# A change to a kernel

A Trainium2 kernel in raw Bass. Each change is traced through the code before it is run; then its result is given, and at the end why.

## The kernel

This version passes the check below. Parts that the changes do not touch are left out, as marked.

~~~python
from contextlib import ExitStack
import math
import numpy as np
import concourse.bass as bass
from concourse import mybir
F32 = mybir.dt.float32
F16 = mybir.dt.float16
ALU = mybir.AluOpType
ACT = mybir.ActivationFunctionType
X = mybir.AxisListType.X
C = 128
P = 128
HW = 32
WS, SS = 8, 4
N = WS * WS
T = HW * HW
NP = T // P
NH, HD = 16, 8
# ... lines 19 to 24 left out
FC = F // P
# ... lines 26 to 28 left out
TG = 512
NR = 2 * 16 * T // TG + NE - 1
RJ = 33
class Signal:
    def __init__(self, sem, per, by=1):
        self.sem, self.per, self.by = sem, per, by
    def at(self, turn, n):
        return turn * (self.per * self.by) + n * self.by
def window_constants():
# ... lines 38 to 44 left out
    img = np.zeros((HW, HW), np.float32)
# ... lines 46 to 53 left out
    for kind in range(4):
        wy, half = (3 if kind >= 2 else 0), kind % 2
        for i in range(4):
            keys[:, i, kind, i, :] = -1.0
        for w in range(2):
# ... lines 59 to 61 left out
            if len(regions) > 1:
                for r, value in enumerate(regions):
                    queries[:, kind, :, 4 + 4 * w + r] = 10.0 * np.tile(m == value, 2)[:, None]
                    keys[:, 4 + 4 * w + r, kind, 2 * w:2 * w + 2, :] = 10.0 * (m == value)
    return rel, queries.reshape(P, 4, P), keys.reshape(P, 4, 4, N), y, x
def build(nc, NB, A, out):
    _, _, _, KY, KX = window_constants()
    with ExitStack() as ctx:
        def sb(name, shape, dt=F32):
            return ctx.enter_context(nc.sbuf_tensor(name, shape, dt))
# ... lines 72 to 79 left out
        def signal(name, per, by=1):
# ... lines 81 to 85 left out
        def apart(eng):
            eng.sem_inc(s_apart, 1)
        def banks(i, n):
            return psum[:, 512 * i:512 * (i + n)]
        def bank(i):
            return banks(i, 1)
        ident = sb("ident", [P, P])
# ... lines 93 to 117 left out
        def phase_setup(c1, W):
            with ExitStack() as c2:
                def sb(name, shape, dt=F32):
                    return c2.enter_context(nc.sbuf_tensor(name, shape, dt))
# ... lines 122 to 124 left out
                wqkT = keep("wqkT", [P, 3 * C])
                projT = keep("projT", [P, C])
                g1, be1, g2, be2 = (keep(n, [P, C]) for n in ("g1", "be1", "g2", "be2"))
# ... lines 128 to 136 left out
                mx2 = keep("mx2", [P, 4, P], F16)
# ... lines 138 to 170 left out
                with nc.Block() as block:
                    @block.sync
                    def _(sp):
                        for dst, name in loads:
                            sp.dma_start(dst[:], A[name]).then_inc(s_load, 16)
                        sp.dma_start(cm[:, 0, :], A["convT"]).then_inc(s_load, 16)
                        sp.dma_start(cm[:, 1, :], A["convmask"]).then_inc(s_load, 16)
                        sp.dma_start(cm[:, 2, :], A["wvT"]).then_inc(s_load, 16)
                        sp.dma_start(stage[:], A["w1"]).then_inc(s_w, 16)
                        sp.wait_ge(s_wdone, 2)
                        sp.dma_start(stage[:], A["w2"]).then_inc(s_w, 16)
# ... lines 182 to 198 left out
                    def _(ac):
# ... lines 200 to 209 left out
                        ac.activation(wvc[:], bank(3)[:, 0:C], ACT.Copy).then_inc(s_ac, 1)
                        ac.wait_ge(s_ac, 4)
                        for k in range(2):
                            half = slice(64 * k, 64 * k + 64)
# ... lines 214 to 217 left out
                    def _(ve):
# ... lines 219 to 223 left out
                        ve.tensor_tensor(projb[:], projb[:], bank(5)[:, 0:C], ALU.add).then_inc(s_ve, 1)
# ... lines 225 to 230 left out
                        for dst, src, at, w in ((qb2, qb, 0, 2 * C), (pb2, projb, 2 * C, C), (fb2, f2b, 3 * C, C)):
                            ve.tensor_copy(b16[:, at:at + w], src[0:64, :]).then_inc(s_ve, 1)
                            ve.tensor_copy(dst[0:1, :], src[0:1, :]).then_inc(s_ve, 1)
                            n += 2
                            ve.wait_ge(s_ve, n)
                            ve.tensor_tensor(dst[32:33, :], src[32:33, :], b16[32:33, at:at + w], ALU.subtract).then_inc(s_ve, 1)
# ... lines 237 to 243 left out
                        for which, (hi, lo) in enumerate(((w1hi, w1lo), (w2hi, w2lo))):
                            ve.wait_ge(s_w, 16 * which + 16)
                            src = stage[:]
                            hi2 = hi[:].rearrange("p a b -> p (a b)") if not which else hi[:].rearrange("p a b c -> p (a b c)")
                            lo2 = lo[:].rearrange("p a b -> p (a b)") if not which else lo[:].rearrange("p a b c -> p (a b c)")
                            ve.tensor_scalar(hi2, src, WSCALE, None, ALU.mult).then_inc(s_wdone, 1)
# ... lines 250 to 255 left out
                    def _(pe):
# ... lines 257 to 259 left out
                        for m in range(N):
                            ky, kx = int(KY[m]), int(KX[m])
                            for half in range(2):
                                for c in range(2):
                                    w = relx[:, 7 - kx + 4 * c, 7 - ky:15 - ky, :].rearrange("q a b -> q (a b)")
                                    i = pe.matmul(bank(1 + m // 32)[64 * half + 32 * c:64 * half + 32 * c + 32,
                                                                    (m % 32) * NH:(m % 32 + 1) * NH],
                                                  w, cpw2[:], start=True, stop=True)
                        i.then_inc(s_pe, 1)
                        pe.wait_ge(s_ve, 2)
                        pe.matmul(bank(4)[:, 0:C], cm[:, 0, :], wout[:], start=True, stop=True)
                        pe.matmul(bank(5)[:, 0:C], vbcol[:], projT[:], start=True, stop=True).then_inc(s_pe, 2)
                        pe.wait_ge(s_ve, 4)
                        pe.matmul(bank(3)[:, 0:C], cm[:, 2, :], cm[:, 3, :], start=True, stop=True).then_inc(s_pe, 1)
        def phase_attention(c1, W):
            BF16 = mybir.dt.bfloat16
            def sb(name, shape, dt=F32):
# ... lines 277 to 284 stand in the diff
            lg = sb("lg", [P, 4 * NH])
            rsq = sb("rsq", [P, 2, 4 * NH])
            kT = sb("kT", [P, 2, 2, P])
            qm = sb("qm", [P, 2, 2, 2, 2, 2, N])
            mT = sb("mT", [P, 2, P], F16)
            pT = sb("pT", [P, 2, 4, 2, 2 * N])
            rs = sb("rs", [P, NH])
            on = sb("on", [P, 2, C])
            onT = sb("onT", [P, 2, P])
            h1 = sb("h1", [P, 2, C])
# ... lines 295 to 314 stand in the diff
                def __init__(self, b, p):
                    if isinstance(b, int):
                        b, p = b + p // NP, p % NP
# ... lines 318 to 324 stand in the diff
                    return Pair(self.b, self.p + d)
                def __sub__(self, d):
                    return self + -d
                def kind(self):
                    return (2 if self.p >= 6 else 0) + self.odd
            def met(eng, s, q, n=1):
                if q.real():
                    eng.wait_ge(s.sem, (s.per * s.by) * NP * q.b + s.by * (s.per * q.p + n))
            def unit(eng, s, q, n=1):
                if q.real():
                    eng.wait_ge(s.sem, (s.per * s.by) * (NP // 2) * q.b + s.by * (s.per * q.u + n))
# ... lines 336 to 342 stand in the diff
            def pieces(q, dram):
                img = dram[q.b].rearrange("(y x) c -> y x c", y=HW)
                wy = q.p // 2
                for w in range(2):
                    for ch in range(2):
                        x0 = (WS * (2 * (q.p % 2) + w) + 4 * ch + SS) % HW
                        q0 = 64 * w + 32 * ch
                        if wy < 3:
                            yield q0, 32, img[8 * wy + SS:8 * wy + SS + 8, x0:x0 + 4, :]
                        else:
# ... lines 353 to 381 stand in the diff
                @block.gpsimd
                def _(gp):
                    def beat(s):
# ... lines 385 to 392 stand in the diff
                            e = bias[:, 0:2].unsqueeze(2).to_broadcast([P, 2, 2, 2 * N])
                            gp.tensor_tensor(p, p, e, ALU.mult).then_inc(pe_ok.sem, 1)
                        q = s - 2
                        if q.real():
                            k = q.p % 4
                            met(gp, mv_ok, q)
                            apart(gp)
                            gp.tensor_tensor(rstd[:, k:k + 1], mv[:, k, 1:2], eps[:, 0:1], ALU.add).then_inc(ve_ok.sem, 1)
                            met(gp, ve_ok, q)
                            gp.tensor_tensor(rstd[:, k:k + 1], rstd[:, k:k + 1], nhalf[:, 0:1], ALU.pow)\
                                .then_inc(rstd_ok.sem, 1)
                            met(gp, rstd_ok, q)
                            met(gp, xb_ok, q)
                            met(gp, h_ok, q)
# ... lines 407 to 413 stand in the diff
                    def masked(q, g):
                        if q.real():
                            ac.activation(qm[:, q.u % 2, :, g % 2, :, g // 2, :],
                                          bank(4)[:, 0:2 * P].rearrange("p (a w t) -> p a w t", a=2, w=2), ACT.Copy, scale=msk[:, g:g + 1]).then_inc(qm_ok.sem, 1)
                    def turned_out(q):
                        if q.real():
                            met(ac, onT_ps, q)
                            met(ac, pj_ps, q - 2)
                            ac.activation(onT[:, q.odd, :], bank(6)[:, 0:P], ACT.Copy).then_inc(onT_ok.sem, 1)
                    def turned_maxima(q):
                        if q.real():
                            met(ac, mT_ps, q)
                            met(ac, t_ps, q - 2)
                            ac.activation(mT[:, q.odd, :], bank(7)[:, 448:512].bitcast(F16), ACT.Copy).then_inc(mT_ok.sem, 1)
# ... lines 428 to 434 left out
                    def even(s):
                        q = s + 2
                        if q.real():
                            unit(ac, tr_ps, q)
                            met(ac, t_ps, q - 3)
                            ac.activation(kT[:, q.u % 2].rearrange("p a t -> p (a t)"), bank(4)[:, 2 * P:4 * P], ACT.Copy)\
                                .then_inc(kT_ok.sem, 1)
                        turned_out(s - 2)
                        masked(q, 0)
                        masked(q, 1)
                        turned_maxima(s + 1)
# ... lines 446 to 457 stand in the diff
                        if q.real():
                            unit(ac, newton, q)
                            unit(ac, qn_ok, q - 2)
                            ac.activation(lg[:], nrm[:], ACT.Ln).then_inc(ln_ok.sem, 1)
                            unit(ac, ln_ok, q)
                            ac.activation(rsq[:, 0, :], lg[:], ACT.Exp, scale=-0.5).then_inc(seed_ok.sem, 1)
                        turned_maxima(s + 1)
                        q = s + 5
                        if q.real():
                            unit(ac, qk_ps, q)
                            unit(ac, tr_ps, q - 4)
                            ac.activation(qk[:, q.u % 2].rearrange("p a k c -> p (a k c)"), bank(4), ACT.Copy)\
                                .then_inc(qk_ok.sem, 1)
                        exponential(s)
                        if q.real():
                            unit(ac, qk_ok, q)
# ... lines 474 to 485 stand in the diff
                @block.vector
                def _(ve):
                    def beat(s):
                        q = s - 2
                        if q.real():
                            met(ve, o_ps, q)
                            ve.reciprocal(rs[:], heads_out[:, :, HD]).then_inc(rs_ok.sem, 1)
                            met(ve, rs_ok, q)
# ... lines 494 to 511 stand in the diff
                        y0, t = rsq[:, 0, :], rsq[:, 1, :]
                        q = s + 4
                        if not s.odd and q.real():
                            unit(ve, sq_ok, q)
                            ve.tensor_reduce(nrm[:], sq[:].rearrange("q (h d) -> q h d", d=HD), X, ALU.add)\
                                .then_inc(ss_ok.sem, 1)
                            unit(ve, ss_ok, q)
                            done(q, ve.tensor_scalar(nrm[:], nrm[:], 1e-24, None, ALU.max), 1)
                        q = s + 3
                        if s.odd and q.real():
                            unit(ve, seed_ok, q)
                            done(q, ve.tensor_tensor(t, y0, y0, ALU.mult), 2)
                            done(q, ve.scalar_tensor_tensor(out=t, in0=t, scalar=-0.5, in1=nrm[:], op0=ALU.mult, op1=ALU.mult), 3)
                            done(q, ve.scalar_tensor_tensor(out=y0, in0=t, scalar=1.5, in1=y0, op0=ALU.add, op1=ALU.mult), 4)
                            q3 = qk[:, q.u % 2].rearrange("p a k (h d) -> p (a k h) d", d=HD)
                            ve.tensor_tensor(q3, q3, y0.unsqueeze(2).to_broadcast([P, 4 * NH, HD]), ALU.mult)\
                                .then_inc(qn_ok.sem, 1)
# ... lines 529 to 543 left out
                def _(pe):
# ... lines 545 to 547 left out
                    def half(w):
                        return slice(64 * w, 64 * w + 64)
                    def scores(q):
# ... lines 551 to 560 left out
                        i.then_inc(s_ps.sem, 1)
# ... lines 562 to 577 left out
                    def sums(q):
# ... lines 579 to 583 left out
                        for j in range(4):
                            for g in range(2):
                                for w in range(2):
                                    h = 2 * j + g
                                    i = pe.matmul(bank(7)[half(w), 2 * (HD + 1) * h:2 * (HD + 1) * (h + 1)],
                                                  pT[:, q.odd, j, w, N * g:N * g + N],
                                                  vd[:, q.u, 2 * q.odd + w, h].rearrange("p k d -> p (k d)"), start=True, stop=True)
                        i.then_inc(o_ps.sem, 1)
                    def out_first(q):
                        if q.real():
                            met(pe, on_ok, q)
                            met(pe, h_ok, q - 1)
                            pe.transpose(bank(6)[:, 0:P], on[:, q.odd, :], ident[:]).then_inc(onT_ps.sem, 1)
# ... lines 597 to 600 left out
                            pe.matmul(bank(6)[:, P:2 * P], ones16[0:64, :], pb2[:], start=False, stop=True)\
                                .then_inc(pj_ps.sem, 1)
                    def even(s):
                        q = s + 2
                        if q.real():
                            unit(pe, qn_ok, q)
                            unit(pe, qk_ok, q + 2)
                            for k in range(2):
                                for a in range(2):
                                    i = pe.transpose(bank(4)[:, P * (2 * k + a):P * (2 * k + a) + P], qk[:, q.u % 2, a, k, :],
# ... lines 611 to 642 stand in the diff
                        if s.odd:
                            odd(s)
                        else:
                            even(s)
                        project(s - 2)
                        q = s + 1
                        if q.real():
                            met(pe, mx_ok, q)
                            met(pe, mT_ok, q - 1)
                            met(pe, on_ok, q - 3)
                            pe.transpose(bank(7)[:, 448:512].bitcast(F16), mx2[:, q.kind(), :], ident16[:]).then_inc(mT_ps.sem, 1)
# ... lines 654 to 659 left out
        def phase_mlp(W):
            TURNS = NB // 2
            assert NB % 2 == 0
            with ExitStack() as c1:
                def sb(name, shape, dt=F32):
                    return c1.enter_context(nc.sbuf_tensor(name, shape, dt))
# ... lines 666 to 674 left out
                x_in = [signal(f"f_x_in{k}", 1, 16) for k in range(4)]
                stored = [signal(f"f_stored{k}", 1, 16) for k in range(4)]
                tr_ps, hi_ok, lo_ok, ve_ok, rstd_ok, xb_ok = (
# ... lines 678 to 684 left out
                    def real(self):
                        return not isinstance(self.g, int) or 0 <= self.g < TURNS
# ... lines 687 to 693 left out
                def met(eng, s, q, n=1):
                    if q.real():
                        eng.wait_ge(s.sem, (s.per * s.by * 4) * q.g + s.by * (s.per * q.k + n))
                def chunk(eng, s, q, f):
                    met(eng, s, q + f // FC, f % FC + 1)
                def landed(eng, q):
                    if q.real():
                        eng.wait_ge(x_in[q.k].sem, 16 * (q.g + 1))
# ... lines 702 to 711 left out
                with nc.Block() as block:
                    @block.sync
                    def _(sp):
                        def load(q):
                            if q.real():
                                p = q - 4
                                if p.real():
                                    sp.wait_ge(stored[p.k].sem, 16 * (p.g + 1))
                                    apart(sp)
                                sp.dma_start(xm[:, q.k], q.rows(x1d)).then_inc(x_in[q.k].sem, 16)
                        load(Group(0, 0))
                        def group(s):
                            load(s + 2)
                            q = s - 1
                            if q.real():
                                met(sp, x_ok, q, 4)
                                apart(sp)
                                sp.dma_start(q.rows(mid), xm[:, q.k]).then_inc(stored[q.k].sem, 16)
                        groups(sp, group)
                        for k in range(4):
                            sp.wait_ge(stored[k].sem, 16 * TURNS)
                    @block.gpsimd
                    def _(gp):
                        def group(s):
                            if s.real():
# ... lines 737 to 739 left out
                                gp.tensor_tensor(xm[:, s.k], xm[:, s.k], be2[:].unsqueeze(1).to_broadcast([P, 4, C]), ALU.add)\
                                    .then_inc(xb_ok.sem, 1)
                            q = s - 1
                            if q.real():
                                met(gp, mv_ok, q, 4)
                                apart(gp)
                                gp.tensor_tensor(rstd[:], mv[:, :, 1], eps[:, 0:4], ALU.add).then_inc(ve_ok.sem, 1)
# ... lines 747 to 751 left out
                    def _(ac):
                        def group(s):
                            for f in range(FC):
# ... lines 755 to 760 left out
                                if f == 1 and q.real():
                                    met(ac, tr_ps, q)
                                    met(ac, h_ps, q - 2, 4)
                                    ac.activation(xh[:, q.r, :], bank(q.r), ACT.Copy).then_inc(hi_ok.sem, 1)
# ... lines 765 to 804 left out
                    def _(pe):
                        def turn(q):
                            if q.real():
# ... lines 808 to 811 left out
                                i.then_inc(tr_ps.sem, 1)
# ... lines 813 to 842 left out
        def phase_landmarks(lnT, klA, xA, xTA, yA, stR, stC):
            assert NB % 2 == 0
            TURNS = NB // 2
            with ExitStack() as c1:
                def sb(name, shape, dt=F32):
                    return c1.enter_context(nc.sbuf_tensor(name, shape, dt))
# ... lines 849 to 869 left out
                var_ok, rstd_ok, lnT_ok, kl_ps, s2_ps, d2_ok, e2_ok, m2_ok, x_ok, xT_ps, xT_ok, xkeep_ok = (
                    signal("l_" + k, 1) for k in ("var_ok rstd_ok lnT_ok kl_ps s2_ps d2_ok e2_ok m2_ok x_ok xT_ps xT_ok "
                                                  "xkeep_ok").split())
                lt_ps, lt_ok, kT_ps, kT_ok, v_ps, v_ok, bar_ok, r2_ok = (
# ... lines 874 to 883 left out
                    def real(self):
                        return not isinstance(self.g, int) or 0 <= self.g < TURNS
# ... lines 886 to 891 left out
                def met(eng, s, q, n=1):
                    if q.real():
                        eng.wait_ge(s.sem, (s.per * s.by * 8) * q.g + s.by * (s.per * q.k + n))
                def known(eng, s, q, n=1):
                    if q.real():
                        eng.wait_ge(s.sem, (s.per * s.by * 2) * q.g + s.by * (s.per * q.odd + n))
# ... lines 898 to 909 left out
                with nc.Block() as block:
                    @block.sync
                    def _(sp):
                        sp.dma_start(t_in[:], mid[0].rearrange("(t p) c -> p t c", p=P)).then_inc(t_land.sem, 16)
                        with sp.Fori(1, NB) as b:
                            sp.wait_ge(lt_ps.sem, lt_ps.at(b, 0))
# ... lines 916 to 933 left out
                    def _(ac):
                        def step(j):
# ... lines 936 to 950 left out
                            if stage == 0 and x.real():
                                known(ac, lnT_ok, x - 4)
                                known(ac, v_ps, x - 4, 2)
                                for u in range(2):
                                    known(ac, lt_ps, x, u + 1)
                                    ac.activation(lt[:, 512 * u:512 * u + 512], bank(7), ACT.Copy).then_inc(lt_ok.sem, 1)
                            if stage in (1, 2) and x.real():
# ... lines 958 to 960 left out
                                ac.activation(kT[x.odd][:, 512 * u:512 * u + 512], bank(7), ACT.Copy).then_inc(kT_ok.sem, 1)
                            if stage == 1 and y.real():
                                known(ac, xT_ps, y)
                                ac.activation(xTA[:, y.image(), :], bank(7)[0:LM, :], ACT.Copy).then_inc(xT_ok.sem, 1)
                        steps(ac, step)
                    @block.vector
                    def _(ve):
                        def step(j):
# ... lines 969 to 980 left out
                            if stage == 3 and x.real():
# ... lines 982 to 984 left out
                                ve.tensor_reduce(m2[:], s2, X, ALU.max).then_inc(m2_ok.sem, 1)
# ... lines 986 to 989 left out
                            if q.real():
                                met(ve, s3_ps, q)
                                ve.tensor_reduce(m3[:, q.h:q.h + 1], banks(2 * (q.k % 2), 2), X, ALU.max).then_inc(m3_ok.sem, 1)
# ... lines 993 to 1006 left out
                            if stage == 0 and y.real():
                                known(ve, e2_ok, y)
                                ve.tensor_reduce(r2[:], e2[:], X, ALU.add).then_inc(r2_ok.sem, 1)
# ... lines 1010 to 1025 left out
                            if stage == 2 and z.real():
# ... lines 1027 to 1034 left out
                                ve.tensor_scalar(rstd[:], mv[:, :, 1], 1e-5, None, ALU.add).then_inc(var_ok.sem, 1)
# ... lines 1036 to 1049 left out
                    def _(pe):
                        def step(j):
# ... lines 1052 to 1060 left out
                            def values(u):
# ... lines 1062 to 1064 left out
                                i.then_inc(v_ps.sem, 1)
# ... lines 1066 to 1107 left out
                            if stage == 1 and y.real():
# ... lines 1109 to 1114 left out
                                i.then_inc(xT_ps.sem, 1)
# ... lines 1116 to 1133 left out
        def phase_pinv(xA, xTA, yA, zA, stR, stC):
            G = min(4, NB)
            with ExitStack() as c1:
                def sb(name, shape, dt=F32):
                    return c1.enter_context(nc.sbuf_tensor(name, shape, dt))
# ... lines 1139 to 1153 left out
                xt_in, x_in, y_in = signal("p_xt_in", G), signal("p_x_in", G), signal("p_y_in", G)
# ... lines 1155 to 1170 left out
                with nc.Block() as block:
                    @block.sync
                    def _(sp):
                        sp.dma_start(i64[:, 0, :], A["i64"]).then_inc(s_i, 16)
                    @block.gpsimd
                    def _(gp):
                        def group(g):
                            for i in range(G):
                                if not first(g):
                                    gp.wait_ge(z_ok.sem, z_ok.at(g - 1, i + 1))
                                gp.tensor_copy(ay[:, i, :, LM:LM + AD],
                                               yA[:, g * G + i, :].rearrange("p (h d) -> p h d", h=4)).then_inc(y_in.sem, 1)
                                gp.tensor_copy(xs[:, i, :], xA[:, g * G + i, :]).then_inc(x_in.sem, 1)
                        groups(gp, group)
                    @block.scalar
                    def _(ac):
                        def bring(g):
                            for i in range(G):
                                if not first(g):
                                    ac.wait_ge(prod.sem, prod.at(g - 1, i + 1))
                                ac.activation(xts[:, i, :], xTA[:, g * G + i, :], ACT.Copy).then_inc(xt_in.sem, 1)
# ... lines 1192 to 1197 left out
                    def _(ve):
# ... lines 1199 to 1203 left out
                        ve.tensor_reduce(mxs[:, 0:1], stR[:].rearrange("p b h -> p (b h)"), X, ALU.max).then_inc(s_m, 1)
# ... lines 1205 to 1252 left out
                    def _(pe):
# ... lines 1254 to 1259 left out
                        def group(g):
# ... lines 1261 to 1266 left out
                            half = lambda k: slice(64 * k, 64 * k + 64)
# ... lines 1268 to 1299 left out
        def phase_mix(lnT, klA, zA, posA, wts):
            assert NB % 2 == 0
            TURNS = NB // 2
            with ExitStack() as c1:
                def sb(name, shape, dt=F32):
                    return c1.enter_context(nc.sbuf_tensor(name, shape, dt))
# ... lines 1306 to 1353 left out
                stored = signal("m_stored", 1, 16)
# ... lines 1355 to 1365 left out
                s_ps, mx_ok, d_ok, e_ok, eT_ps, eT_ok, o_ps, r_ok, on_ok, onT_ps, onT_ok, w_ps, t2_ok, st_ok = (
# ... lines 1367 to 1374 left out
                    def real(self):
                        return not isinstance(self.g, int) or 0 <= self.g < TURNS
# ... lines 1377 to 1382 left out
                def met(eng, s, q):
                    if q.real():
                        eng.wait_ge(s.sem, (s.by * 16) * q.g + s.by * (q.k + 1))
# ... lines 1386 to 1401 left out
                with nc.Block() as block:
# ... lines 1403 to 1534 left out
                    def _(ve):
# ... lines 1536 to 1562 left out
                        def gate_logits(y):
                            known(ve, lg_ps, y)
                            ve.tensor_tensor(lg[:], bank(1)[:, 0:NP * NE].rearrange("p (t e) -> p t e", e=NE),
                                             gb[:].unsqueeze(1).to_broadcast([P, NP, NE]), ALU.add).then_inc(gate.sem, 1)
                            known(ve, gate, y, 1)
                            ve.tensor_reduce(lm[:], lg[:], X, ALU.max).then_inc(gate.sem, 1)
# ... lines 1569 to 1571 left out
                        def gate_compare(y):
                            known(ve, ex_ok, y)
                            ve.tensor_reduce(lm[:], lg[:], X, ALU.add).then_inc(gate.sem, 1)
# ... lines 1575 to 1587 left out
                        def gate_choose(y):
# ... lines 1589 to 1594 left out
                            ve.tensor_tensor(flat(gt), flat(gt), flat(eq), ALU.add).then_inc(gate.sem, 1)
                            known(ve, gate, y, 10)
                            ve.tensor_reduce(rank[:].rearrange("p t e -> p (t e)"), gt[:].rearrange("p t a b -> p (t a) b"),
                                             X, ALU.add).then_inc(gate.sem, 1)
# ... lines 1599 to 1612 left out
                        def positions(w):
                            known(ve, pos_ps, w)
                            ve.tensor_tensor(pb[:], bank(6)[:, 256:256 + NP * NE].rearrange("p (t e) -> p t e", e=NE),
                                             ebase[:].unsqueeze(1).to_broadcast([P, NP, NE]), ALU.add).then_inc(pos.sem, 1)
                            ve.tensor_reduce(red[:], mk16[:].rearrange("p t e -> p e t"), X, ALU.add).then_inc(pos.sem, 1)
# ... lines 1618 to 1623 left out
                            ve.tensor_tensor(run16[:], run16[:], red[:], ALU.add).then_inc(run_ok.sem, 1)
                            known(ve, pos, w, 3)
                            ve.tensor_reduce(posf[:].rearrange("p k t -> p (k t)"), prod[:].rearrange("p k t e -> p (k t) e"),
                                             X, ALU.add).then_inc(pos.sem, 1)
                            old = w - 2 * NP
                            if old.real():
                                ve.wait_ge(sent[w.odd].sem, sent[w.odd].at(old.g + 1, 0))
# ... lines 1631 to 1633 left out
                        def step(j):
# ... lines 1635 to 1650 left out
                            if j.t == 0 and y.real():
# ... lines 1652 to 1656 left out
                                ve.tensor_scalar(rstd[:], mv[:, :, 1], 1e-5, None, ALU.add).then_inc(var_ok.sem, 1)
# ... lines 1658 to 1667 left out
                            if j.t == 5 and y.real():
# ... lines 1669 to 1671 left out
                                ve.tensor_tensor(x16[:, y.image(), T:2 * T], xf[:], xh[:], ALU.subtract).then_inc(lo_ok.sem, 1)
# ... lines 1673 to 1678 left out
                    def _(pe):
                        pe.wait_ge(m_load, 16 * len(LOADS))
                        def step(j):
# ... lines 1682 to 1690 left out
                            if q.real():
# ... lines 1692 to 1694 left out
                                pe.matmul(bank(2 + q.r), qT[q.odd][:, q.t * P:(q.t + 1) * P],
                                          klm[q.odd][:].rearrange("p h l -> p (h l)"), start=True, stop=True)\
                                    .then_inc(s_ps.sem, 1)
                            q = j - 1
                            if q.real():
                                met(pe, on_ok, q)
                                met(pe, t2_ok, q - 1)
                                pe.transpose(bank(0)[:, 0:P], on[:, q.r, :], ident[:]).then_inc(onT_ps.sem, 1)
# ... lines 1703 to 1718 left out
                            if j.t == 1 and w.real():
# ... lines 1720 to 1725 left out
                                at = bank(6)[:, 256:256 + NP * NE]
# ... lines 1727 to 1772 left out
        def phase_experts(lnT, posA, wts):
            NRC = NR * FC
            NQ = 2 * NB
            NC = NRC + NQ * 2 * FC
            with ExitStack() as c1:
                def sb(name, shape, dt=F32):
                    return c1.enter_context(nc.sbuf_tensor(name, shape, dt))
# ... lines 1780 to 1803 left out
                cnt_ps, slot_ps, tab_ps, zero_ok, pad_ok, tab_ok = (
                    sem("e_" + k) for k in "cnt_ps slot_ps tab_ps zero_ok pad_ok tab_ok".split())
# ... lines 1806 to 1810 left out
                h_ps, g_ok, hi_a, hi_v, lo_ok, y_ps = (sem("e_" + k) for k in "h_ps g_ok hi_a hi_v lo_ok y_ps".split())
# ... lines 1812 to 1831 left out
                with nc.Block() as block:
                    @block.sync
                    def _(sp):
# ... lines 1835 to 1839 left out
                        for e in range(NE):
                            at = sp.value_load(pad[0:1, e:e + 1], min_val=0, max_val=NE * RJ * TG)
                            sp.dma_start(xv(at), zero[:]).then_inc(filled, 16)
                        sp.wait_ge(filled, 16 * (NE + 1))
                        sp.wait_ge(tab_ok, 2)
                        def load(s):
                            f = sp.value_load(tab[0:1, 1, s:s + 1], min_val=0, max_val=NE * RJ)
                            if s >= 3:
                                sp.wait_ge(h_ps, FC * (s - 2))
                            sp.dma_start_transpose(xt[:, s % 3], xs[bass.ds(f * TG, TG), :]).then_inc(xt_in[s % 3], 16)
# ... lines 1850 to 1910 left out
                    def _(ve):
# ... lines 1912 to 1916 left out
                        ve.tensor_tensor(pad[:], cnt[0:1, :], ebase[0:1, :], ALU.add).then_inc(pad_ok, 1)
# ... lines 1918 to 1921 left out
                        ve.tensor_reduce(cp[:], es[:], X, ALU.add).then_inc(prep, 1)
# ... lines 1923 to 1937 left out
                        ve.tensor_scalar(tab[:, 1, :], bank(7)[0:1, 0:NR], float(NE * RJ), None, ALU.add).then_inc(tab_ok, 1)
# ... lines 1939 to 1942 left out
                        ve.tensor_reduce(nt[:], more[:], X, ALU.add).then_inc(nt_ok, 1)
                        ve.wait_ge(nt_ok, 2)
                        ve.tensor_scalar(step_at[:], nt[:], float(TG), -float(RJ * TG), ALU.mult, ALU.add).then_inc(nt_ok, 1)
                        ve.wait_ge(nt_ok, 3)
                        def packed(e):
# ... lines 1948 to 1957 left out
                            ve.tensor_tensor(posY[:], posY[:] if e > 1 else pos, off[:], ALU.add).then_inc(idx_ok, 1)
# ... lines 1959 to 1964 left out
                        def shared_sum(q):
# ... lines 1966 to 1968 left out
                            ve.scalar_tensor_tensor(out=a, in0=bank(4 + (NR + q) % 2), scalar=1.0 / WSCALE, in1=a,
                                                    op0=ALU.mult, op1=ALU.add).then_inc(sum_ok, 1)
                        def routed_sum(q, t):
                            if t == 0:
                                ve.wait_ge(got_in[q % 2], 16 * 8 * (q // 2 + 1))
                            for k in range(2):
# ... lines 1975 to 1977 left out
                                ve.scalar_tensor_tensor(out=a, in0=got[:, q % 2, k, t, :], scalar=wts[:, q // 2, i:i + 1],
                                                        in1=a, op0=ALU.mult, op1=ALU.add).then_inc(sum_ok, 1)
                        for c in range(NC):
# ... lines 1981 to 1997 left out
                            else:
                                q, at = (c - NRC) // (2 * FC), (c - NRC) % (2 * FC)
# ... lines 2000 to 2093 left out
        posA = sb("posA", [P, NB, 2 * NP])
        wts = sb("wts", [P, NB, 2 * NP])
# ... lines 2096 to 2098 left out
def host_arrays(inp):
    rel, queries, keys, _, _ = window_constants()
    f = lambda a: np.ascontiguousarray(a)
    rows = lambda a, *s: f(np.broadcast_to(np.reshape(a, (1, *s)), (P, *s)))
    I = {k: np.asarray(v) for k, v in inp.items()}
    L0 = lambda k: I["L0_conv_" + k]
    w1 = np.concatenate([I["L1_ffn_sw1"], I["L1_ffn_rw1"]])
    w2 = np.concatenate([I["L1_ffn_sw2"], I["L1_ffn_rw2"]])
    bb = np.concatenate([I["L1_ffn_sb1"], I["L1_ffn_rb1"]])
    kernel_w = I["L1_attn_conv_w"][:, 0]
    hh, cc = np.meshgrid(np.arange(AH), np.arange(AD), indexing="ij")
    hh, cc = hh.reshape(-1), cc.reshape(-1)
    convT = kernel_w[hh[None, :] - hh[:, None] + 16, cc[None, :] % 2, cc[:, None]]
# ... lines 2112 to 2117 stand in the diff
    rid16 = np.zeros((P, 4), np.float16)
    for k in range(2):
        e = p // 32 + 4 * k
        esel[p, k, e] = 1.0
        rid16[:, k] = e + 2
        rid16[:, 2 + k] = RJ * e + tile_of - RJ * NE
    rconst = np.concatenate([np.repeat((TG * tile_of)[:, None], 2, 1), esel.reshape(P, 2 * NE),
                             np.broadcast_to(np.arange(NR), (P, NR)),
                             np.broadcast_to(TG * np.arange(32), (P, 32))], axis=1).astype(np.float32)
# ... lines 2127 to 2133 stand in the diff
        "i64": i64, "tri": rows(np.tril(np.ones((NE, NE), np.float32), -1), NE, NE), "wqkv2": f(wqkv2), "wvT": f(wqkv2[:, 2 * C:].T), "wout": f(I["L1_attn_Wout"]),
        "bout": rows(I["L1_attn_bout"], C), "gw": f(I["L1_ffn_gate_w"].T), "gb": rows(I["L1_ffn_gate_b"], NE),
        "b2r": f(I["L1_ffn_rb2"]), "b2s": rows(I["L1_ffn_sb2"], 2, C), "headmask": headmask,
        "b1": f(bb.reshape(NX, FC, P).transpose(2, 0, 1)), "convT": f(convT), "convmask": convmask,
        "w1": f(w1.transpose(2, 0, 1)).reshape(P, NX * F),
        "w2": f(w2.reshape(NX, C, FC, P).transpose(3, 0, 2, 1)).reshape(P, NX * F),
        "wqkT": f(np.concatenate([L0("qkv_w")[:2 * C], L0("qkv_w")[2 * C:].reshape(NH // 2, 2, HD, C).swapaxes(0, 1).reshape(C, C)]).T), "qb": rows(np.concatenate([L0("q_bias"), np.zeros_like(L0("q_bias"))]), 2 * C),
        "projT": f(L0("proj_w").T), "projb": rows(L0("proj_b"), C),
        "vbcol": f(np.broadcast_to(L0("v_bias")[:, None], (C, P))),
        "g1": rows(L0("norm1_g"), C), "be1": rows(L0("norm1_b"), C),
        "g2": rows(L0("norm2_g"), C), "be2": rows(L0("norm2_b"), C),
        "f1T": f(L0("fc1_w").T), "f1b": f(L0("fc1_b").reshape(FC, P).T),
        "f2T": f(L0("fc2_w").T.reshape(FC, P, C).transpose(1, 0, 2)), "f2b": rows(L0("fc2_b"), C),
        "ls": f(L0("logit_scale").reshape(NH)[p // HD][:, None]), "cpw1": f(L0("cpb_w1").T), "cpb1": f(L0("cpb_b1")[:, None]),
        "cpw2": f(L0("cpb_w2").T), "rel": rel, "mx2": queries, "selk": keys,
        "headcol": f((p[:, None] // HD % 4 == np.arange(4)).astype(np.float32)),
    }
def kernel(**inputs):
# ... lines 2152 to 2155 left out
    A = {k[3:]: nc.dram_tensor(k, a.shape, mybir.dt.from_np(a.dtype), kind="ExternalInput").ap()
         for k, a in arrays.items()}
    NB = arrays["in_x"].shape[0]
# ... lines 2159 to 2162 left out
~~~

## The check

Each version is built for the chip and then run in the instruction-level simulator with its race detector on. The run must end, and the outputs must be finite and agree with the reference within bounds. A version can fail by a data race, a semaphore race, a deadlock, NaN or inf, wrong values, a read of memory that it has not written, or a refusal by the build. The simulator fills memory that was never written with NaN and refuses most reads of bytes that still belong to an earlier tile. The race detector takes semaphore waits and drains, with what follows from them, as order. Queue order serves between TensorE's matmuls and transposes, except in the row-tile case below; on another engine it does not order a compute instruction's write after an earlier compute instruction's read, whatever the distance. It also counts as data races, when nothing orders them, two engines on one PSUM bank and 32-partition quadrant, reads included; two matmuls from different row tiles of one tiling mode into one bank and quadrant; and two Pool instructions in which different Q7 cores both read or both write the same 16 partitions, the cores being counted from each operand's start partition. A wait on an engine's compute instruction covers its earlier compute instructions. Most reads of SBUF or PSUM bytes last written under another tensor's name are refused, padding included.

## Change 1, to the kernel above

~~~diff
--- before.py
+++ after.py
@@ -277,8 +277,8 @@
                 return c1.enter_context(nc.sbuf_tensor(name, shape, dt))
             wqkT, projT, g1, be1, qb2, pb2, msk, eps, mx2, selk, rpbx, vd = (
                 W[k] for k in "wqkT projT g1 be1 qb2 pb2 msk eps mx2 selk rpbx vd".split())
-            xw = sb("xw", [P, NP, C])
-            xT = sb("xT", [P, 2, 4, N])
+            xw = sb("xw", [P, 2, NP, C])
+            xT = sb("xT", [P, 2, 2 * NP, N])
             qk = sb("qk", [P, 2, 2, 2, C])
             sq = sb("sq", [P, 4 * C])
             nrm = sb("nrm", [P, 4 * NH])
@@ -295,20 +295,20 @@
             st = sb("st", [P, 4, 6])
             mv = sb("mv", [P, 4, 2])
             rstd = sb("rstd", [P, 4])
-            x1 = sb("x1", [P, NP, C])
+            x1 = sb("x1", [P, 2, NP, C])
             beside = psum[:, 0:4 * 512].rearrange("q (j c) -> q j c", j=4)
             heads, turned = beside[:, :, 0:256], beside[:, :, 256:512]
             bias = rpbx[:].rearrange("p (j g) n -> p j (g n)", j=4)
             heads_out = bank(7)[:, 0:NH * (HD + 1)].rearrange("q (h d) -> q h d", d=HD + 1)
             psig = lambda name, per=1, by=1: signal("w_" + name, per, by)
-            x_in = [psig(f"x_in{p}", 1, 16) for p in range(NP)]
+            x_in = [psig(f"x_in{r}", 2, 16) for r in range(2)]
             stored = [psig(f"stored{p}", 1, 16) for p in range(NP)]
             (s_ps, mx_ok, mT_ps, mT_ok, t_ps, pe_ok, o_ps, pd_ok, rs_ok, on_ok, onT_ps, onT_ok, v_ps, v_ok, pj_ps, st_ok, mv_ok, h_ok, ve_ok, rstd_ok,
              xb_ok, x1_ok, hr_ok) = (psig(k) for k in (
                  "s_ps mx_ok mT_ps mT_ok t_ps pe_ok o_ps pd_ok rs_ok on_ok onT_ps onT_ok v_ps v_ok pj_ps st_ok mv_ok h_ok ve_ok rstd_ok "
                  "xb_ok x1_ok hr_ok").split())
-            xT_ps, xT_ok, qk_ps, qk_ok, sq_ok, ss_ok, ln_ok, seed_ok, qn_ok, tr_ps, kT_ok = (
-                psig(k) for k in "xT_ps xT_ok qk_ps qk_ok sq_ok ss_ok ln_ok seed_ok qn_ok tr_ps kT_ok".split())
+            qk_ps, qk_ok, sq_ok, ss_ok, ln_ok, seed_ok, qn_ok, tr_ps, kT_ok = (
+                psig(k) for k in "qk_ps qk_ok sq_ok ss_ok ln_ok seed_ok qn_ok tr_ps kT_ok".split())
             pr_ok = psig("pr_ok", 2)
             qm_ok, newton = psig("qm_ok", 4), psig("newton", 4)
             class Pair:
@@ -318,7 +318,7 @@
                     else:
                         b, p = (b + p // NP if p // NP else b), p % NP
                     self.b, self.p = b, p
-                    self.u, self.odd = p // 2, p % 2
+                    self.u, self.odd, self.r = p // 2, p % 2, b % 2
                 def real(self):
                     return not isinstance(self.b, int) or 0 <= self.b < NB
                 def __add__(self, d):
@@ -336,7 +336,7 @@
             PIECES = [4] * 6 + [8] * 2
             def landed(eng, q):
                 if q.real():
-                    eng.wait_ge(x_in[q.p].sem, 16 * PIECES[q.p] * (q.b + 1))
+                    eng.wait_ge(x_in[q.r].sem, x_in[q.r].at(q.b // 2 + 1, 0))
             def written(eng, q):
                 if q.real():
                     eng.wait_ge(stored[q.p].sem, 16 * PIECES[q.p] * (q.b + 1))
@@ -353,29 +353,30 @@
                             yield q0, 16, img[28:32, x0:x0 + 4, :]
                             yield q0 + 16, 16, img[0:4, x0:x0 + 4, :]
             def beats(eng, body):
-                for s in range(-6, NP * NB + 4):
+                for s in range(-5, NP * NB + 4):
                     body(Pair(0, s))
             with nc.Block() as block:
                 @block.sync
                 def _(sp):
-                    def load(q):
-                        if q.real():
-                            met(sp, xb_ok, q - 8)
-                            apart(sp)
-                            unit(sp, xT_ps, q - 8)
-                            apart(sp)
-                            for q0, n, src in pieces(q, A["x"]):
-                                sp.dma_start(xw[q0:q0 + n, q.p, :], src).then_inc(x_in[q.p].sem, 16)
-                    for p in range(4):
-                        load(Pair(0, p))
+                    def load(b):
+                        met(sp, xb_ok, Pair(b - 2, 7))
+                        unit(sp, v_ps, Pair(b - 2, 6))
+                        unit(sp, qk_ps, Pair(b - 2, 6))
+                        apart(sp)
+                        sp.dma_start(xT[:, b % 2], A["xT"][b]).then_inc(x_in[b % 2].sem, 16)
+                        sp.dma_start(xw[:, b % 2], A["x"][b]).then_inc(x_in[b % 2].sem, 16)
+                    load(0)
+                    load(1)
                     def beat(s):
-                        load(s + 10)
+                        n = s + 12
+                        if n.p == 0 and n.real() and n.b >= 2:
+                            load(n.b)
                         q = s - 2
                         if q.real():
                             met(sp, x1_ok, q)
                             apart(sp)
                             for q0, n, dst in pieces(q, x1d):
-                                sp.dma_start(dst, x1[q0:q0 + n, q.p, :]).then_inc(stored[q.p].sem, 16)
+                                sp.dma_start(dst, x1[q0:q0 + n, q.r, q.p, :]).then_inc(stored[q.p].sem, 16)
                     beats(sp, beat)
                     for p in range(NP):
                         written(sp, Pair(NB - 1, p))
@@ -385,8 +386,8 @@
                         q = s + 4
                         if q.real():
                             landed(gp, q)
-                            written(gp, q - 8)
-                            gp.tensor_tensor(x1[:, q.p, :], xw[:, q.p, :], be1[:], ALU.add).then_inc(xb_ok.sem, 1)
+                            written(gp, q - 16)
+                            gp.tensor_tensor(x1[:, q.r, q.p, :], xw[:, q.r, q.p, :], be1[:], ALU.add).then_inc(xb_ok.sem, 1)
                         if s.real():
                             met(gp, pr_ok, s)
                             p = pT[:, s.odd, 0:2]
@@ -407,7 +408,7 @@
                             apart(gp)
                             gp.tensor_tensor(h1[:, q.odd, :], h1[:, q.odd, :], rstd[:, k:k + 1].to_broadcast([P, C]), ALU.mult)                                .then_inc(hr_ok.sem, 1)
                             met(gp, hr_ok, q)
-                            gp.tensor_tensor(x1[:, q.p, :], x1[:, q.p, :], h1[:, q.odd, :], ALU.add).then_inc(x1_ok.sem, 1)
+                            gp.tensor_tensor(x1[:, q.r, q.p, :], x1[:, q.r, q.p, :], h1[:, q.odd, :], ALU.add).then_inc(x1_ok.sem, 1)
                     beats(gp, beat)
                 @block.scalar
                 def _(ac):
@@ -446,12 +447,6 @@
                         masked(q, 2)
                         masked(q, 3)
                         exponential(s)
-                        q = s + 6
-                        if q.real():
-                            unit(ac, xT_ps, q)
-                            unit(ac, v_ps, q - 4)
-                            ac.activation(xT[:, q.u % 2].rearrange("p w t -> p (w t)"), bank(5)[:, 0:2 * P], ACT.Copy)\
-                                .then_inc(xT_ok.sem, 1)
                     def odd(s):
                         turned_out(s - 2)
                         q = s + 3
@@ -474,12 +469,14 @@
                             unit(ac, ss_ok, q - 2)
                             ac.activation(sq[:], qk[:, q.u % 2].rearrange("p a k c -> p (a k c)"), ACT.Square)\
                                 .then_inc(sq_ok.sem, 1)
+                        q = s + 3
+                        if q.real():
                             unit(ac, v_ps, q)
                             met(ac, o_ps, q - 7)
                             for k in range(2):
                                 half = slice(64 * k, 64 * k + 64)
                                 i = ac.activation(vd[half, q.u, :, :, k, 0:HD],
-                                                  bank(5)[half, 256:512].rearrange("p (w h d) -> p w h d", w=4, d=HD), ACT.Copy)
+                                                  bank(5)[half, 0:256].rearrange("p (w h d) -> p w h d", w=4, d=HD), ACT.Copy)
                             i.then_inc(v_ok.sem, 1)
                     ac.preload_act_table_set("natural_log_exp_and_others")
                     beats(ac, lambda s: odd(s) if s.odd else even(s))
@@ -494,18 +491,18 @@
                             met(ve, onT_ps, q - 2)
                             ve.tensor_tensor(on[:, q.odd, :].rearrange("p (h d) -> p h d", d=HD), heads_out[:, :, 0:HD],
                                              rs[:].unsqueeze(2).to_broadcast([P, NH, HD]), ALU.mult).then_inc(on_ok.sem, 1)
+                        q = s + 1
+                        if q.real():
+                            met(ve, s_ps, q)
+                            met(ve, mT_ps, q - 2)
+                            ve.tensor_reduce(mx2[:, q.kind(), :].rearrange("p (j r) -> p j r", j=4)[:, :, 0:4],
+                                             heads.rearrange("q j (g m) -> q j g m", g=4), X, ALU.max).then_inc(mx_ok.sem, 1)
                         q = s - 1
                         if q.real():
                             met(ve, pr_ok, q, 2)
                             p = pT[:, q.odd, 2:4]
                             e = bias[:, 2:4].unsqueeze(2).to_broadcast([P, 2, 2, 2 * N])
                             ve.tensor_tensor(p, p, e, ALU.mult).then_inc(pd_ok.sem, 1)
-                        q = s + 1
-                        if q.real():
-                            met(ve, s_ps, q)
-                            met(ve, mT_ps, q - 2)
-                            ve.tensor_reduce(mx2[:, q.kind(), :].rearrange("p (j r) -> p j r", j=4)[:, :, 0:4],
-                                             heads.rearrange("q j (g m) -> q j g m", g=4), X, ALU.max).then_inc(mx_ok.sem, 1)
                         def done(q, i, n):
                             i.then_inc(newton.sem, 1)
                             unit(ve, newton, q, n)
@@ -611,32 +608,29 @@
                                                      ident[:])
                             i.then_inc(tr_ps.sem, 1)
                         out_first(s - 2)
-                        q = s + 6
+                        q = s + 4
                         if q.real():
                             landed(pe, q)
-                            landed(pe, q + 1)
                             unit(pe, v_ok, q - 2)
-                            for a in range(2):
-                                i = pe.transpose(bank(5)[:, P * a:P * a + P], xw[:, q.p + a, :], ident[:])
-                            i.then_inc(xT_ps.sem, 1)
+                            for w in range(4):
+                                for k in range(2):
+                                    i = pe.matmul(bank(5)[half(k), N * w:N * w + N], xT[:, q.r, 2 * q.p + w, :],
+                                                  wqkT[:, 2 * C + 64 * k:2 * C + 64 * k + 64], start=True, stop=True)
+                            i.then_inc(v_ps.sem, 1)
                     def odd(s):
                         out_first(s - 2)
                         q = s + 5
                         if q.real():
-                            unit(pe, xT_ok, q)
+                            landed(pe, q)
+                            unit(pe, qk_ok, q - 2)
                             unit(pe, kT_ok, q - 4)
                             unit(pe, qm_ok, q - 4, 4)
                             for a in range(2):
                                 o = bank(4)[:, 2 * C * a:2 * C * a + 2 * C]
-                                x = xT[:, q.u % 2, 2 * a:2 * a + 2].rearrange("p w t -> p (w t)")
+                                x = xT[:, q.r, 2 * q.p + 2 * a:2 * q.p + 2 * a + 2].rearrange("p w t -> p (w t)")
                                 pe.matmul(o, x, wqkT[:, 0:2 * C], start=True, stop=False)
                                 i = pe.matmul(o, ones16[0:64, :], qb2[:], start=False, stop=True)
                             i.then_inc(qk_ps.sem, 1)
-                            for w in range(4):
-                                for k in range(2):
-                                    i = pe.matmul(bank(5)[half(k), 256 + N * w:256 + N * w + N], xT[:, q.u % 2, w, :],
-                                                  wqkT[:, 2 * C + 64 * k:2 * C + 64 * k + 64], start=True, stop=True)
-                            i.then_inc(v_ps.sem, 1)
                     def beat(s):
                         if (s + 1).real():
                             scores(s + 1)
@@ -2112,6 +2106,8 @@
     convmask = (cc[None, :] // 2 == cc[:, None] // 2).astype(np.float32)
     headmask = np.zeros((P, AH), np.float32)
     headmask[np.arange(P), hh] = 0.25
+    img = np.roll(I["x"], (-SS, -SS), (1, 2)).reshape(-1, 4, WS, 2, 2, 2, 4, C)
+    pairs = img.transpose(0, 1, 3, 4, 5, 2, 6, 7).reshape(-1, NP, P, C)
     p = np.arange(P)
     tile_of = p % 32
     esel = np.zeros((P, 2, NE), np.float32)
@@ -2127,7 +2123,7 @@
     i64 = np.concatenate([np.eye(LM, dtype=np.float32)] * 2)
     wqkv2 = I["L1_attn_Wqkv"]
     return {
-        "x": f(I["x"]).reshape(-1, T, C),
+        "x": f(pairs.swapaxes(1, 2)), "xT": f(pairs.reshape(-1, T, C).swapaxes(1, 2)),
         "ident": np.eye(P, dtype=np.float32), "ident16": np.eye(P, dtype=np.float16),
         "tri16": np.triu(np.ones((P, P), np.float16), 1), "ones16": np.ones((P, P), np.float16),
         "ebase": rows(np.arange(NE, dtype=np.float32) * (RJ * TG), NE), "rconst": f(rconst), "rid16": rid16,
~~~

### Trace

1. The hunks in order.
 - `xw` becomes `[P, 2, NP, C]`; `xT` becomes `[P, 2, 2 * NP, N]`.
 - `x1` becomes `[P, 2, NP, C]`. `x_in` becomes two signals with per=2, by=16. `stored` stays at eight signals, one per pair position. `xT_ps` and `xT_ok` go.
 - `Pair` gains `r = b % 2`.
 - `landed` waits on `x_in[q.r]`.
 - `beats` starts at -5. `load` takes a whole image with two DMAs.
 - SP stores from `x1[.., q.r, q.p]`; Pool waits `written(gp, q - 16)` in place of `q - 8`.
 - Pool's last add uses the new `x1` index.
 - ACT loses the xT copy; the V copy moves to q = s+3 and reads bank 5 columns 0:256.
 - VectorE takes the maxima before the pT product.
 - PE: V matmuls move to the even beat at q = s+4; Q/K wait `qk_ok` of q-2.
 - Host: `x` is re-laid out and `xT` is added.

2. Host layout. `img` has axes (b, wy, y, xp, w, ch, x, c). The transpose gives (b, wy, xp, w, ch, y, x, c). The pair is 2*wy+xp and the row is 64w+32ch+4y+x. The old `pieces` used `q0 = 64 * w + 32 * ch` with 8 by 4 pixels starting at +SS modulo 32, and the roll by -SS gives the same. `"x"` is [b, P, NP, C] and fits `xw[:, b % 2]`. `"xT"` is [b, C, T], whose [128, 1024] goes into [128, 16, 64]. The element counts agree, and the kept store already pairs differing shapes ([32, 128] with [8, 4, 128]). `NB` still reads dim 0. The roll on axes 1 and 2 needs a four-axis input; the shape of `I["x"]` is not printed, though "nhwc" in the name fits.

3. `x_in` counts. Image 0 adds 16+16 = 32 to `x_in[0]`, and `at(0 // 2 + 1, 0)` = 32. Image 2 needs 64. Can image 2's DMAs add before image 0's wait is met? `load(2)` waits `xb_ok` of Pair(0,7) and `v_ps` and `qk_ps` of Pair(0,6). Each follows a `landed` wait of its engine for image 0. The order holds, and the full count of both DMAs is awaited.

4. Reuse of `xw` and `xT`. The only reader of `xw` left is Pool's xb add; the `xb_ok` wait covers Pool's earlier ones. The readers of `xT` are the V and Q/K matmuls of units 0 to 3, and `v_ps` = 4(b-1) and `qk_ps` = 4(b-1) cover them. Indices: `2 * q.p + w` reaches 12+3 = 15 of 16. Closed.

5. Can `load(b)` deadlock? It is called at SP beat 8b-12. The xb of index 8b-9 is at Pool beat 8b-13, V of 8b-10 at PE beat 8b-14, Q/K at PE beat 8b-15. The first users are PE beat 8b-5 (Q/K) and Pool beat 8b-4. Pool beat s waits for the store of pair s-12, issued at SP beat s-10. No cycle appears.

6. PE and ACT on banks 4 and 5. Q/K of pair 0 run at s=-5, V at s=-4, and the V copy on ACT at s=-3. V of q waits `v_ok` of q-2, copied at ACT beat q-5, one beat earlier. Bank 4: at s=-3, Q/K of pair 2 must follow ACT's copy of pair 0, and the transposes that used to order this do not run yet. The new `unit(pe, qk_ok, q - 2)` supplies it. In a middle trip `kT_ok` and `qm_ok` of q-4 also hold. The V copy into `vd[.., q.u]` replaces the unit of the previous image, pairs q-8 and q-7, and still waits `o_ps` of q-7. Closed.

7. VectorE order. At beat s the maxima wait `s_ps` of s+1, which `scores(s + 1)` gives at the front of PE beat s. Would PE wait before that for `pd_ok` of s-1, now later on VectorE? VectorE already needs `o_ps` only of s-2 at that beat, which fits sums(s-1) in PE beat s after the scores. The calling lines of `sums` are left out, so this is not fully closed.

8. `x1` slots. The slot of (r, p) returns after two images, so q takes the slot of q-16 and `written(gp, q - 16)` names the right earlier store. As a data dependence this is right. But `written` also did another job, since `stored[p]` has one semaphore for each p and none for r. Pairs q and q+8 both add to `stored[p]`. What keeps the store of q+8 from starting before the store of q has completed?

9. Before the change, Pool waited `written(q)` ahead of the xb of q+8. So `x1_ok` of q+8, and the store behind it, came after the store of q landed. After the change, SP's store of q+8 waits only `met(sp, x1_ok, q)` for that pair. Pool gives this at beat q+10. In that beat its first instruction is the xb of pair q+14, which waited `written` of q-2. So Pool knows about stores up to q-2 and not about the store of q.

10. Numbers, with p=0, PIECES 4, 64 per image. Pair 0's store is issued at SP beat 2. Pair 8's is issued at SP beat 10 after `x1_ok` = 9. By Pool beat 10 the xb of pair 14 has been done, whose wait is on pair -2 and is skipped. So no wait on `stored[0]` has been made at all. At beat 12 Pool does the xb of pair 16 and waits `stored[0] >= 64`. Four DMAs of pair 0 and four of pair 8 may be in flight then, each adding 16, so 64 can be reached by a mixture. In the middle, pair 24 is issued at beat 26 when pair 16's store is only known through the wait at beat 28; the same holds there.

11. Does another wait on SP close it? `load(2)` at beat 4 waits `xb_ok`, `v_ps` and `qk_ps`, none behind a wait for the store of pair 0. `load(3)` at beat 12 needs the xb of pair 15, behind `written` of pair -1, which is skipped. SP's own waits on `stored` come only after the loop. Does queue order serve? The Trainium skill's DMA page says completion is not FIFO per issuing engine, and that two DMAs in flight on one semaphore can fill each other's count. It does not close.

12. Is the wait ever reached? It needs pair 16, thus three images. `NR = 2 * 16 * T // TG + NE - 1` sizes for sixteen images, so it runs. The end wait takes the full total and is unaffected.

13. Remaining: SBUF growth is 4+4+6 = 14 KiB per partition, and the total cannot be formed from the printed lines. Operands are legal: fp32 matmuls into 64-column slots of one bank, and DMAs into SBUF.

14. Forecast: the loads, bank 5 and the layout hold. The failing point is `stored[p]`, where the second image's store can add while the first image's wait is still pending. This lacks an ordering on any schedule, and a checker of semaphores meets it at the first reuse. The `x1` overwrite it could permit is its consequence. The hidden calls of `sums` and the unseen space total are lesser doubts.

Verdict before the run: it fails with a semaphore race (chance of passing: 9 in 100).

### Result

The version failed with a semaphore race.

~~~text
SemaphoreRace: Pool (I-1636) waits for semaphore $104 w_stored0 >= 64, which can be met by SP (I-470) (incremented it to 16), SP (I-471) (incremented it to 32), SP (I-472) (incremented it to 48), SP (I-473) (incremented it to 64) and also by SP (I-532) (incremented it to 80), SP (I-533) (incremented it to 96), SP (I-534) (incremented it to 112), SP (I-535) (incremented it to 128): on hardware the wait may pass after either.
~~~

## Trying a fix

Steps 8 to 11 found it: Pool's `w_stored0 >= 64` is for pair 0 (I-470 to I-473), while pair 8 (I-532 to I-535) adds unordered. SP must await q-8's store before issuing q's; this one wait serves all eight signals without adding semaphores.

~~~diff
--- before.py
+++ after.py
@@ -375,4 +375,5 @@
                         if q.real():
                             met(sp, x1_ok, q)
+                            written(sp, q - 8)
                             apart(sp)
                             for q0, n, dst in pieces(q, x1d):
~~~

Each store of q now follows every increment of q-8 on the same `stored[p]`, so an increment that Pool's wait does not count comes after those it counts. The double `x1` stays. SP waits for a DMA issued eight beats earlier, which needs nothing later, so no deadlock appears. The end totals and the semaphore number are unchanged. What remains is a hidden second fault, in the left-out `sums` or `scores` waits or in bank 5. Chance of passing: 86 in 100.

The patched version passed the check.

The pass confirms that SP's wait for `stored` of q-8 supplies the missing order; the patched version was not run on a chip. It cures the fault and keeps both image slots of `x1`. It gives up the overlap of the stores of q-8 and q, and a stalled SP also holds back the loads queued behind. Another place to mend is `stored` itself, with one signal for each r and p.

## Why change 1 failed

A wait for a count is safe when an increment that it did not count is ordered after the wait, or after the increments that it counted. The message and the Trainium skill's DMA page rest on this: two DMAs in flight on one semaphore can fill a count before the first has landed. Before the change `written(gp, q - 8)` gave the order. On a chip Pool could then overwrite `x1` while pair 0's store still reads it (not run).

The trace in hindsight. The forecast was right, by the real cause. Steps 8 to 11 decided it. Recounted, beats 10, 12, 26 and 28 and the counts 32, 64 and 14 KiB stand.

Step 6 is false in "the transposes that used to order this": for pair 2 the transposes in bank 4 run too late in either version. The order came from `unit(pe, v_ok, q - 2)` before the removed transposes of `xw` (PE beat -4), because ACT's V copy of pair 0 then followed its copy of bank 4 in beat -5, and again from the removed `unit(pe, xT_ok, q)`, because ACT's xT copy of pair 2 came in beat -4. The conclusion about `qk_ok` holds.

Step 7 rested on left-out `sums` calls, step 13 on an unformed space total, and step 2 on an unprinted input shape. The patched version's pass settles these three for the check, as it keeps those lines. Step 12's three images were inferred; the message's wait confirms them.

To carry over. When a buffer gains slots and its reuse wait moves to an older store, check whether that wait also kept two stores off one DMA semaphore; if it did, give the semaphores as many slots as the buffer, or order the later store's increments after those of the earlier store, or after the wait that counts them.
